# A change to a kernel

A Trainium2 kernel in Tile for eight cores. Each change is traced through the code before it is run; then its result is given, and at the end why.

## The inputs

From the reference program:

~~~python
kernel_name = 'mk_xattn_ffn_d1_seqx_r4_b990bf'
~~~

The reference program's inputs, by name, type and shape, before any split over the cores:

~~~text
x: bfloat16 [4, 512, 512]
ctx_2048: bfloat16 [4, 1024, 512]
L0_xattn_Wq: bfloat16 [512, 512]
L0_xattn_Wg: bfloat16 [512, 512]
L0_xattn_bg: bfloat16 [512]
L0_xattn_Wkv: bfloat16 [1024, 512]
L0_xattn_Wo: bfloat16 [512, 512]
L0_ffn_Wr: bfloat16 [512, 8]
L0_ffn_We: bfloat16 [8, 512, 512]
L0_ffn_be: bfloat16 [8, 512]
~~~

## The kernel

This version passes the check below.

~~~python
import contextlib
from concourse import bass, mybir
from concourse.libnrt import (
    PhysicalAddress,
    get_dma_mask_from_physical,
    logical_to_physical_core_id,
)
BF = mybir.dt.bfloat16
F32 = mybir.dt.float32
AF = mybir.ActivationFunctionType
ALU = mybir.AluOpType
WARM = 20
def input_shard_spec():
    return {
        "x": (("core_a", "core_b"), "hbm", None),
        "ctx_2048": (("core_a", "core_b"), "hbm", None),
        "L0_xattn_Wq": (("core_b", "hbm"), None),
        "L0_xattn_Wg": (("core_b", "hbm"), None),
        "L0_xattn_Wo": (("core_a", "core_b", "hbm"), None),
    }
def kernel(tc, ins, outs):
    ET = mybir.EngineType
    with tc.manual_schedule(engines={ET.PE, ET.Activation, ET.DVE, ET.SP, ET.Pool}):
        _body(tc, ins, outs)
def _body(tc, ins, outs):
    nc = tc.nc
    out = outs[0]
    x, ctx = ins["x"], ins["ctx_2048"]
    Wq, Wg, bg = ins["L0_xattn_Wq"], ins["L0_xattn_Wg"], ins["L0_xattn_bg"]
    Wkv, Wo = ins["L0_xattn_Wkv"], ins["L0_xattn_Wo"]
    Wr, We, be = ins["L0_ffn_Wr"], ins["L0_ffn_We"], ins["L0_ffn_be"]
    groups = [list(range(8))]
    with (
        tc.sbuf_pool(name="const", bufs=1) as cp,
        tc.sbuf_pool(name="work", bufs=2) as wp,
        tc.psum_pool(name="ps", bufs=4) as pp,
        contextlib.ExitStack() as es,
    ):
        def mm_tile(shape, name):
            return pp.tile(shape, F32, tag="mm", bufs=4, name=name)
        def tp_tile(shape, name, dt=BF):
            return pp.tile(shape, dt, tag="tp", bufs=2, name=name)
        ctx_sb = cp.tile([128, 4, 512], BF, name="ctx_sb")
        wkv_sb = cp.tile([128, 8, 512], BF, name="wkv_sb")
        x_sb = cp.tile([128, 2, 512], BF, name="x_sb")
        w2_sb = cp.tile([128, 2, 512], BF, name="w2_sb")
        wo_sb = cp.tile([64, 512], BF, name="wo_sb")
        we_sb = [cp.tile([128, 4, 512], BF, name=f"we_sb{e}") for e in range(8)]
        wr_sb = cp.tile([128, 4, 8], BF, name="wr_sb")
        be_sb = cp.tile([16, 512], BF, name="be_sb")
        bg4 = cp.tile([4, 128], BF, name="bg4")
        def rows(ap):
            return ap.rearrange("(j p) d -> p j d", p=128)
        ctx_r, wkv_r = rows(ctx[0]), rows(Wkv)
        nc.scalar.dma_start(out=ctx_sb[:, 0, :], in_=ctx_r[:, 0, :])
        nc.sync.dma_start(out=wkv_sb[:, 0:2, :], in_=wkv_r[:, 0:2, :])
        nc.sync.dma_start(out=wkv_sb[:, 2:4, :], in_=wkv_r[:, 2:4, :])
        nc.scalar.dma_start(out=ctx_sb[:, 1, :], in_=ctx_r[:, 1, :])
        nc.sync.dma_start(out=wkv_sb[:, 4:6, :], in_=wkv_r[:, 4:6, :])
        nc.sync.dma_start(out=wkv_sb[:, 6:8, :], in_=wkv_r[:, 6:8, :])
        nc.sync.dma_start(out=ctx_sb[:, 2:4, :], in_=ctx_r[:, 2:4, :])
        nc.sync.dma_start(out=w2_sb[:, 0, :], in_=Wq[:, :])
        nc.sync.dma_start(out=w2_sb[:, 1, :], in_=Wg[:, :])
        nc.sync.dma_start(out=wo_sb[:], in_=Wo[:, :])
        nc.sync.dma_start(out=x_sb[:], in_=rows(x[0]))
        nc.sync.dma_start(out=bg4[:], in_=bg.rearrange("(g p) -> g p", p=128))
        nc.sync.dma_start(out=wr_sb[:], in_=rows(Wr))
        def load_expert(e, after=None):
            ld = nc.sync.dma_start(out=we_sb[e][:], in_=rows(We[e]))
            if after is not None:
                tc.add_manual_dep(
                    ld.ins, after.ins.name,
                    mybir.DependencyInfo(mybir.DependencyClass.Sync, mybir.DependencyReason.DATA),
                    reason="the exchange goes first on the DMA engines")
        ident = cp.tile([128, 128], BF, name="ident")
        ones = cp.tile([128, 128], BF, name="ones")
        mhalf = cp.tile([128, 1], F32, name="mhalf")
        nc.vector.memset(ones[:], 1.0)
        nc.vector.memset(mhalf[:], -0.5)
        nc.gpsimd.affine_select(
            out=ident[:], in_=ones[:], compare_op=ALU.is_equal, fill=0.0, base=0,
            pattern=[[-1, 128]], channel_multiplier=1,
        )
        bd = cp.tile([128, 4, 128], BF, name="bd")
        ksc = cp.tile([128, 64], BF, name="ksc")
        nc.vector.memset(bd[:], 0.0)
        nc.vector.memset(ksc[:], 0.0)
        va = [cp.tile([128, 16, 33], BF, name=f"va{s}") for s in range(4)]
        for s in range(4):
            nc.gpsimd.memset(va[s][:, :, 32:33], 1.0)
        zero8 = cp.tile([128, 8], F32, name="zero8")
        nc.vector.memset(zero8[:], 0.0)
        nmean_w = cp.tile([128, 1], BF, name="nmean_w")
        nc.vector.memset(nmean_w[:], -1.0 / 512.0)
        nc.gpsimd.memset(be_sb[:], 0.0)
        nc.sync.dma_start(out=be_sb[0:8, :], in_=be[:, :])
        sel = cp.tile([16, 8, 128], BF, name="sel")
        nc.gpsimd.tensor_copy(out=sel[:], in_=ident[0:16, 8:16].unsqueeze(2).to_broadcast([16, 8, 128]))
        load_expert(0)
        load_expert(1)
        warm = mm_tile([128, 128], "warm")
        for _ in range(WARM):
            nc.tensor.matmul(warm[:], lhsT=ones[:], rhs=ones[:], start=True, stop=True)
        dve_pid = nc.vector.partition_id()
        def evac(eng, dst, src):
            if eng == "v":
                nc.vector.tensor_copy(out=dst, in_=src)
            else:
                nc.scalar.copy(out=dst, in_=src)
        def transpose_pair(w_nat, ot0, wT, col0):
            ps = pp.tile([128, 4, 256], BF, tag="mm", bufs=4, name="w_ps")
            for o in range(2):
                for dt in range(4):
                    nc.tensor.transpose(
                        ps[:, dt, o * 128 : o * 128 + 128], w_nat[:, ot0 + o, dt * 128 : dt * 128 + 128], ident[:])
            evac("v", wT[:, 0:2, col0 : col0 + 256], ps[:, 0:2, :])
            evac("a", wT[:, 2:4, col0 : col0 + 256], ps[:, 2:4, :])
        def transpose_rows(src, dst, eng):
            ps = tp_tile([128, 4, 128], "tp_ps")
            for dt in range(4):
                nc.tensor.transpose(ps[:, dt, :], src[:, dt * 128 : dt * 128 + 128], ident[:])
            evac(eng, dst, ps[:])
        chunks = [(0, 0, 512), (1, 0, 256), (1, 256, 256)]
        wall = cp.tile([128, 8, 772], BF, name="wall")
        kva = cp.tile([128, 8, 132], BF, name="kva")
        allr = [cp.tile([128, 7, n], BF, name=f"allr{c}") for c, (t, f0, n) in enumerate(chunks)]
        cc = es.enter_context(tc.collective(
            replica_groups=groups, shared_outs=[wall[:], kva[:]] + [a[:] for a in allr], sems=2 + len(chunks)))
        wkT = cp.tile([128, 4, 512], BF, name="wkT")
        wvT = cp.tile([128, 4, 512], BF, name="wvT")
        ctxT = [cp.tile([128, 4, 128], BF, name=f"ctxT{s}") for s in range(4)]
        kvpool = tc.psum_pool(name="kvpool", bufs=1)
        kp_ = kvpool.__enter__()
        kvps = kp_.tile([128, 4, 33], F32, name="kvps")
        def k_mm(s):
            kp = mm_tile([128, 512], "kp")
            for dt in range(4):
                nc.tensor.matmul(kp[:], lhsT=ctxT[s][:, dt, :], rhs=wkT[:, dt, :], start=dt == 0, stop=dt == 3)
            return kp
        def k_ev(kp):
            ek = wp.tile([128, 512], BF, name="ek")
            nc.scalar.activation(ek[:], kp[:], AF.Exp)
            rk = wp.tile([128, 512], BF, name="rk")
            nc.vector.tensor_scalar(out=rk[:], in0=ek[:], scalar1=1.0, scalar2=None, op0=ALU.min)
            kf = wp.tile([128, 512], BF, name="kf", bufs=4)
            nc.vector.scalar_tensor_tensor(out=kf[:], in0=kp[:], scalar=0.0, in1=rk[:], op0=ALU.max, op1=ALU.add)
            return kf
        def v_tile(s):
            vp = mm_tile([128, 16, 32], "vp")
            for dt in range(4):
                nc.tensor.matmul(vp[:], lhsT=ctxT[s][:, dt, :], rhs=wvT[:, dt, :], start=dt == 0, stop=dt == 3)
            nc.scalar.copy(out=va[s][:, :, 0:32], in_=vp[:])
        def kv_acc(s, kf):
            for g in range(4):
                for j in range(4):
                    h = 4 * g + j
                    nc.tensor.matmul(
                        kvps[32 * j : 32 * j + 32, g, :], lhsT=kf[:, h * 32 : h * 32 + 32], rhs=va[s][:, h, :],
                        start=(s == 0 and g == 0), stop=(s == 3), skip_group_check=True,
                    )
        def stats(src):
            st = wp.tile([128, 6], F32, name="bn_st")
            nc.vector.bn_stats(out=st[:], in_=src)
            mv = wp.tile([128, 2], F32, name="bn_mv")
            nc.vector.bn_aggr(out=mv[:], in_=st[:])
            return mv
        def rstd(mv):
            ve = wp.tile([128, 1], F32, name="bn_ve")
            nc.gpsimd.tensor_scalar_add(ve[:], mv[:, 1:2], 1e-5)
            rs = wp.tile([128, 1], F32, name="bn_rs")
            nc.gpsimd.tensor_tensor(out=rs[:], in0=ve[:], in1=mhalf[:], op=ALU.pow)
            return rs
        transpose_pair(wkv_sb, 0, wkT, 0)
        transpose_rows(ctx_sb[:, 0, :], ctxT[0][:], "a")
        transpose_pair(wkv_sb, 2, wkT, 256)
        transpose_rows(ctx_sb[:, 1, :], ctxT[1][:], "a")
        transpose_pair(wkv_sb, 4, wvT, 0)
        kp0 = k_mm(0)
        transpose_pair(wkv_sb, 6, wvT, 256)
        w1_sb = cp.tile([128, 512], BF, name="w1_sb")
        nc.vector.tensor_copy(out=w1_sb[:], in_=w2_sb[:, bass.ds(dve_pid // 4, 1), :].rearrange("p o f -> p (o f)"))
        kf0 = k_ev(kp0)
        kp1 = k_mm(1)
        v_tile(0)
        transpose_rows(ctx_sb[:, 2, :], ctxT[2][:], "a")
        wsend = cp.tile([128, 772], BF, name="wsend")
        wps = tp_tile([128, 768], "wps")
        for dt in range(4):
            nc.tensor.transpose(
                wps[:, dt * 128 : dt * 128 + 128],
                w1_sb[:, dt * 128 : dt * 128 + 128], ident[:])
        for dt in range(4):
            nc.tensor.transpose(
                wps[:, 512 + dt * 64 : 576 + dt * 64], wo_sb[:, dt * 128 : dt * 128 + 128], ident[0:64, 0:64])
        wms = tp_tile([128, 4], "wms", F32)
        for dt in range(4):
            nc.tensor.matmul(
                wms[:, dt : dt + 1], lhsT=wo_sb[:, dt * 128 : dt * 128 + 128], rhs=nmean_w[0:64, :], start=True, stop=True)
        nc.vector.tensor_copy(out=wsend[:, 0:768], in_=wps[:])
        nc.vector.tensor_copy(out=wsend[:, 768:772], in_=wms[:])
        inc = cc.remote_dma_broadcast_einops(wall[:], wsend[:], remote_sem=cc.sems[0], repeat="R p f -> S p R f")
        cc.wait_inc(cc.sems[0], inc, acquire=[wall[:]])
        load_expert(2, cc.last_trigger)
        kf1 = k_ev(kp1)
        transpose_rows(ctx_sb[:, 3, :], ctxT[3][:], "v")
        mvs_x = [stats(x_sb[:, t, :]) for t in range(2)]
        rss_x = [rstd(mv) for mv in mvs_x]
        nmx8 = []
        for t in range(2):
            nm = wp.tile([128, 1], F32, name="nmx8")
            nc.vector.tensor_scalar(out=nm[:], in0=mvs_x[t][:, 0:1], scalar1=-0.125, scalar2=None, op0=ALU.mult)
            nmx8.append(nm)
        v_tile(1)
        kp2 = k_mm(2)
        kv_acc(0, kf0)
        xns = []
        for t in range(2):
            xn = wp.tile([128, 512], BF, name="xn")
            nc.vector.tensor_scalar(out=xn[:], in0=x_sb[:, t, :], scalar1=mvs_x[t][:, 0:1], scalar2=rss_x[t][:], op0=ALU.subtract, op1=ALU.mult)
            xns.append(xn)
        kf2 = k_ev(kp2)
        kp3 = k_mm(3)
        v_tile(2)
        kv_acc(1, kf1)
        kf3 = k_ev(kp3)
        v_tile(3)
        xnT = cp.tile([128, 4, 256], BF, name="xnT")
        transpose_rows(xns[0][:], xnT[:, :, 0:128], "a")
        kv_acc(2, kf2)
        transpose_rows(xns[1][:], xnT[:, :, 128:256], "v")
        kv_acc(3, kf3)
        kvc = cp.tile([128, 4, 33], BF, name="kvc")
        nc.vector.tensor_copy(out=kvc[:], in_=kvps[:])
        kvpool.__exit__(None, None, None)
        inc = cc.remote_dma_broadcast_einops(
            kva[:], kvc[:].rearrange("p g e -> p (g e)"), remote_sem=cc.sems[1], repeat="R p f -> S p R f")
        cc.wait_inc(cc.sems[1], inc, acquire=[kva[:]])
        load_expert(3, cc.last_trigger)
        for e in range(4, 8):
            load_expert(e)
        bgT = cp.tile([128, 4], F32, name="bgT")
        bps = tp_tile([128, 4], "bps")
        nc.tensor.transpose(bps[:], bg4[:], ident[0:4, 0:4])
        nc.scalar.mul(bgT[:], bps[:], 0.5)
        qf = cp.tile([128, 4, 256], BF, name="qf")
        th = cp.tile([128, 4, 256], BF, name="th")
        def q_proj(g2):
            qp = mm_tile([128, 2, 256], "qp")
            for gg in range(2):
                g = g2 * 2 + gg
                for dt in range(4):
                    nc.tensor.matmul(qp[:, gg, :], lhsT=wall[:, g, dt * 128 : dt * 128 + 128], rhs=xnT[:, dt, :], start=dt == 0, stop=dt == 3)
            return qp
        def q_exp(qp):
            eq = wp.tile([128, 2, 256], BF, name="eq")
            nc.scalar.activation(eq[:], qp[:], AF.Exp)
            return eq
        def q_phi(g2, qp, eq):
            rq = wp.tile([128, 2, 256], BF, name="rq")
            nc.vector.tensor_scalar(out=rq[:], in0=eq[:], scalar1=1.0, scalar2=None, op0=ALU.min)
            nc.vector.scalar_tensor_tensor(out=qf[:, 2 * g2 : 2 * g2 + 2, :], in0=qp[:], scalar=0.0, in1=rq[:], op0=ALU.max, op1=ALU.add)
        def g_proj(g2):
            gp = mm_tile([128, 2, 256], "gp")
            for gg in range(2):
                g = g2 * 2 + gg
                for dt in range(4):
                    nc.tensor.matmul(gp[:, gg, :], lhsT=wall[:, 4 + g, dt * 128 : dt * 128 + 128], rhs=xnT[:, dt, :], start=dt == 0, stop=dt == 3)
            for gg in range(2):
                g = g2 * 2 + gg
                nc.scalar.activation(th[:, g, :], gp[:, gg, :], AF.Tanh, bias=bgT[:, g : g + 1], scale=0.5)
        qp0 = q_proj(0)
        qp1 = q_proj(1)
        eq0, eq1 = q_exp(qp0), q_exp(qp1)
        q_phi(0, qp0, eq0)
        g_proj(0)
        kvs = cp.tile([128, 4, 33], BF, name="kvs")
        pair = (dve_pid // 2) * 2
        nc.vector.tensor_tensor(
            out=kvs[:].rearrange("p g e -> p (g e)"), in0=kva[:, bass.ds(pair, 1), :].rearrange("p o f -> p (o f)"),
            in1=kva[:, bass.ds(pair + 1, 1), :].rearrange("p o f -> p (o f)"), op=ALU.add)
        for j in range(4):
            p = slice(32 * j, 32 * j + 32)
            nc.vector.tensor_copy(
                out=ksc[p, j : j + 61 : 20], in_=kvs[p, :, 32:33].rearrange("p g o -> p (g o)"))
        q_phi(1, qp1, eq1)
        for j in range(4):
            p = slice(32 * j, 32 * j + 32)
            evac("v" if j < 2 else "a", bd[p, :, 32 * j : 32 * j + 32], kvs[p, :, 0:32])
        g_proj(1)
        oppool = tc.psum_pool(name="oppool", bufs=1)
        op_ = oppool.__enter__()
        ops = [op_.tile([128, 512], F32, name=f"op{t}") for t in range(2)]
        agT = [cp.tile([128, 4, 128], BF, name=f"agT{t}") for t in range(2)]
        dn = tp_tile([128, 2, 16], "dn", F32)
        for t in range(2):
            for g in range(4):
                nc.tensor.matmul(dn[:, t, :], lhsT=qf[:, g, t * 128 : t * 128 + 128], rhs=ksc[:, g * 16 : g * 16 + 16], start=g == 0, stop=g == 3)
        de = wp.tile([128, 32], F32, name="de")
        nc.vector.tensor_scalar(out=de[:], in0=dn[:].rearrange("p t h -> p (t h)"), scalar1=1e-6, scalar2=2.0, op0=ALU.add, op1=ALU.mult)
        zr = wp.tile([128, 32], BF, name="zr")
        with nc.allow_low_precision("z is a matmul operand"):
            nc.vector.reciprocal(out=zr[:], in_=de[:])
        zx = [wp.tile([128, 512], BF, name=f"zx{t}") for t in range(2)]
        for t in range(2):
            nc.scalar.copy(
                out=zx[t][:].rearrange("p (h e) -> p h e", e=32),
                in_=zr[:, t * 16 : t * 16 + 16].unsqueeze(2).to_broadcast([128, 16, 32]))
        tgs = []
        def att_num(t):
            ts = slice(t * 128, t * 128 + 128)
            num = mm_tile([128, 4, 128], "num")
            for g in range(4):
                nc.tensor.matmul(num[:, g, :], lhsT=bd[:, g, :], rhs=qf[:, g, ts], start=True, stop=True)
            tg = wp.tile([128, 4, 128], F32, name="tg")
            nc.vector.scalar_tensor_tensor(out=tg[:], in0=th[:, :, ts], scalar=1.0, in1=num[:], op0=ALU.add, op1=ALU.mult)
            tgs.append(tg)
        def att_z(t):
            nc.tensor.matmul(ops[t][:], lhsT=ident[:], rhs=x_sb[:, t, :], start=True, stop=False, skip_group_check=True)
            zb = mm_tile([128, 4, 128], "zb")
            for g in range(4):
                nc.tensor.matmul(zb[:, g, :], lhsT=zx[t][:, g * 128 : g * 128 + 128], rhs=ident[:], start=True, stop=True)
            nc.vector.tensor_tensor(out=agT[t][:], in0=tgs[t][:], in1=zb[:], op=ALU.mult)
        att_num(0)
        att_num(1)
        att_z(0)
        att_z(1)
        mvs, rss, hls, x2Ts, loTs, lgs = {}, {}, {}, {}, {}, {}
        def o_proj(t):
            op = ops[t][:]
            for g in range(4):
                nc.tensor.matmul(
                    op.rearrange("p (r o) -> p r o", o=64), lhsT=agT[t][:, g, :],
                    rhs=wall[:, :, 512 + g * 64 : 576 + g * 64], start=False, stop=g == 3, skip_group_check=True)
        nmeans = {}
        def mean(t):
            mm = tp_tile([128, 8], "mm8", F32)
            for g in range(4):
                nc.tensor.matmul(mm[:], lhsT=agT[t][:, g, :], rhs=wall[:, :, 768 + g], start=g == 0, stop=g == 3)
            nmean = wp.tile([128, 1], F32, name="nmean")
            junk = wp.tile([128, 8], F32, name="junk8")
            nc.vector.scalar_tensor_tensor(
                out=junk[:], in0=mm[:], scalar=nmx8[t][:], in1=zero8[:], op0=ALU.add, op1=ALU.add, accum_out=nmean[:])
            nmeans[t] = nmean
        def ln2_hi(t):
            hi = wp.tile([128, 512], BF, name="hi")
            nc.scalar.activation(hi[:], ops[t][:], AF.Identity, bias=nmeans[t][:], scale=1.0)
            hls[t] = hi
        def ln2_stats(t):
            mvs[t] = stats(ops[t][:])
            rss[t] = rstd(mvs[t])
        def ln2_lo(t):
            lo = wp.tile([128, 512], BF, name="lo")
            nc.vector.scalar_tensor_tensor(
                out=lo[:], in0=ops[t][:], scalar=mvs[t][:, 0:1], in1=hls[t][:], op0=ALU.subtract, op1=ALU.subtract)
            return lo
        def x2_tr(t, src, dst, eng):
            d = wp.tile([128, 4, 128], BF, name=dst)
            transpose_rows(src[:], d[:], eng)
            return d
        def logits(t):
            lg = tp_tile([128, 8], "lg", F32)
            for dt in range(4):
                nc.tensor.matmul(lg[:], lhsT=x2Ts[t][:, dt, :], rhs=wr_sb[:, dt, :], start=dt == 0, stop=False)
            for dt in range(4):
                nc.tensor.matmul(lg[:], lhsT=loTs[t][:, dt, :], rhs=wr_sb[:, dt, :], start=False, stop=dt == 3)
            lgs[t] = lg
        gts, gbs = {}, {}
        def router(t):
            lg, rs = lgs[t], rss[t]
            ls = wp.tile([128, 8], F32, name="ls")
            nc.vector.tensor_scalar(out=ls[:], in0=lg[:], scalar1=rs[:], scalar2=None, op0=ALU.mult)
            m8 = wp.tile([128, 8], F32, name="m8")
            nc.vector.max(out=m8[:], in_=ls[:])
            nm = wp.tile([128, 1], F32, name="nm")
            nc.vector.tensor_scalar(out=nm[:], in0=m8[:, 0:1], scalar1=-1.0, scalar2=None, op0=ALU.mult)
            ex = wp.tile([128, 8], F32, name="ex")
            nc.scalar.activation(ex[:], ls[:], AF.Exp, bias=nm[:], scale=1.0)
            yield
            nc.vector.memset(m8[:, 2:8], 3.0e38)
            mr = wp.tile([128, 8], F32, name="mr")
            nc.vector.match_replace(out=mr[:], in_to_replace=m8[:], in_values=ls[:], imm_value=-3.0e38)
            ge = wp.tile([128, 8], F32, name="ge")
            sm = wp.tile([128, 1], F32, name="sm")
            nc.vector.scalar_tensor_tensor(out=ge[:], in0=mr[:], scalar=-2.9e38, in1=ex[:], op0=ALU.is_lt, op1=ALU.mult, accum_out=sm[:])
            yield
            rsm = wp.tile([128, 1], F32, name="rsm")
            nc.vector.reciprocal(out=rsm[:], in_=sm[:])
            g16 = wp.tile([128, 16], BF, name="g16")
            gt = wp.tile([128, 8], F32, name="gt")
            if t == 0:
                nc.vector.tensor_scalar(out=gt[:], in0=ge[:], scalar1=rsm[:], scalar2=rs[:], op0=ALU.mult, op1=ALU.mult)
            nc.vector.tensor_scalar(out=g16[:, 0:8], in0=ge[:], scalar1=rsm[:], scalar2=None, op0=ALU.mult)
            nc.vector.tensor_scalar(out=g16[:, 8:16], in0=ge[:], scalar1=rsm[:], scalar2=rs[:], op0=ALU.mult, op1=ALU.mult)
            gts[t], gbs[t] = gt, g16
            yield
        def gates_tr(t):
            gtp = tp_tile([16, 128], "gtp")
            nc.tensor.transpose(gtp[:], gbs[t][:], ident[:])
            gT = wp.tile([16, 128], BF, name="gT")
            nc.scalar.copy(out=gT[:], in_=gtp[:])
            gTs[t] = gT
        def bias_acc(t):
            nc.tensor.matmul(ops[t][:], lhsT=gTs[t][:], rhs=be_sb[:], start=False, stop=False, skip_group_check=True)
        gTs, gbcs, gxs = {}, [cp.tile([128, 8, 128], BF, name=f"gbc{t}") for t in range(2)], {}
        def spread(t, h):
            gp = tp_tile([128, 4, 128], "gbp", F32)
            for e in range(4):
                nc.tensor.matmul(gp[:, e, :], lhsT=sel[:, 4 * h + e, :], rhs=gTs[t][:], start=True, stop=True)
            nc.scalar.copy(out=gbcs[t][:, 4 * h : 4 * h + 4, :], in_=gp[:])
        def scale_in(t, e):
            gx = wp.tile([128, 4, 128], BF, name="gx", bufs=12)
            nc.vector.tensor_tensor(
                out=gx[:], in0=x2Ts[t][:], in1=gbcs[t][:, e, :].unsqueeze(1).to_broadcast([128, 4, 128]), op=ALU.mult)
            gxs[t, e] = gx
        def acc_mm(t, e, f0=0, n=512):
            for dt in range(4):
                nc.tensor.matmul(
                    ops[t][:, f0 : f0 + n], lhsT=gxs[t, e][:, dt, :], rhs=we_sb[e][:, dt, f0 : f0 + n],
                    start=False, stop=(e == 7 and dt == 3), skip_group_check=True)
        res = [cp.tile([128, n], BF, name=f"res{c}") for c, (t, f0, n) in enumerate(chunks)]
        chain = []
        def exp_mm(e):
            ep = mm_tile([128, 512], "ep")
            for dt in range(4):
                nc.tensor.matmul(ep[:], lhsT=x2Ts[0][:, dt, :], rhs=we_sb[e][:, dt, :], start=dt == 0, stop=dt == 3)
            return ep
        def exp_evac(e, ep):
            acc = wp.tile([128, 512], F32, name="acc", bufs=3)
            if e == 0:
                nc.vector.tensor_scalar(out=acc[:], in0=ep[:], scalar1=gts[0][:, 0:1], scalar2=None, op0=ALU.mult)
            else:
                nc.vector.scalar_tensor_tensor(
                    out=acc[:], in0=ep[:], scalar=gts[0][:, e : e + 1], in1=chain[-1][:], op0=ALU.mult, op1=ALU.add)
            chain.append(acc)
        mean(0)
        o_proj(0)
        ln2_hi(0)
        mean(1)
        o_proj(1)
        ln2_hi(1)
        ln2_stats(0)
        x2Ts[0] = x2_tr(0, hls[0], "x2T", "v")
        lo0 = ln2_lo(0)
        ep0 = exp_mm(0)
        ln2_stats(1)
        lo1 = ln2_lo(1)
        loTs[0] = x2_tr(0, lo0, "loT", "a")
        x2Ts[1] = x2_tr(1, hls[1], "x2T", "a")
        ep1 = exp_mm(1)
        logits(0)
        r0, r1 = router(0), router(1)
        for _ in range(3):
            next(r0)
        loTs[1] = x2_tr(1, lo1, "loT", "a")
        ep2 = exp_mm(2)
        logits(1)
        exp_evac(0, ep0)
        ep3 = exp_mm(3)
        gates_tr(0)
        next(r1)
        bias_acc(0)
        spread(0, 1)
        exp_evac(1, ep1)
        next(r1)
        ep4 = exp_mm(4)
        scale_in(0, 5)
        next(r1)
        scale_in(0, 6)
        scale_in(0, 7)
        exp_evac(2, ep2)
        exp_evac(3, ep3)
        exp_evac(4, ep4)
        acc_mm(0, 5)
        gates_tr(1)
        acc_mm(0, 6)
        bias_acc(1)
        spread(1, 0)
        spread(1, 1)
        acc_mm(0, 7)
        acc1 = wp.tile([128, 256], F32, name="acc1")
        nc.scalar.copy(out=acc1[:], in_=ops[1][:, 256:512])
        for e in range(4):
            scale_in(1, e)
        nc.vector.tensor_tensor(out=res[0][:], in0=ops[0][:], in1=chain[-1][:], op=ALU.add)
        for e in range(4, 8):
            scale_in(1, e)
        for e in range(8):
            acc_mm(1, e, 0, 256)
        nc.vector.tensor_copy(out=res[1][:], in_=ops[1][:, 0:256])
        ep = mm_tile([128, 256], "epl")
        for e in range(8):
            for dt in range(4):
                nc.tensor.matmul(
                    ep[:], lhsT=gxs[1, e][:, dt, :], rhs=we_sb[e][:, dt, 256:512],
                    start=(e == 0 and dt == 0), stop=(e == 7 and dt == 3))
        nc.vector.tensor_tensor(out=res[2][:], in0=ep[:], in1=acc1[:], op=ALU.add)
        for arm in tc.SwitchCoreId([mybir.EngineType.Pool], n=512):
            rank = arm.logical % 8
            root = logical_to_physical_core_id(arm.logical - rank, arm.node_id_4, trn_type="TRN2")
            pa = PhysicalAddress.from_phys(root, node_id=arm.node_id_4)
            if rank:
                mask = get_dma_mask_from_physical(arm.pa.phys, root)
                for c in range(len(chunks)):
                    cc.remote_dma(allr[c][:, rank - 1, :], res[c][:], remote_sem=cc.sems[2 + c],
                                  pid=pa.pnc, routing_id=pa.rid, dma_engine_mask=mask)
            else:
                cc.wait_entry_barrier(synchronizes=[a[:] for a in allr])
                masks = [
                    get_dma_mask_from_physical(
                        logical_to_physical_core_id(arm.logical + r, arm.node_id_4, trn_type="TRN2"), root)
                    for r in range(1, 8)
                ]
                tot = sum(bin(m).count("1") for m in masks)
                for c in range(len(chunks)):
                    cc.wait_inc(cc.sems[2 + c], tot, acquire=[allr[c][:]])
        es.close()
        o_r = out.rearrange("b (h t p) f -> p (b h) t f", h=2, t=2, p=128)
        pid = nc.partition_id()
        with tc.If(pid == 0):
            for c, (t, f0, n) in enumerate(chunks):
                nc.sync.dma_start(out=o_r[:, 0, t, f0 : f0 + n], in_=res[c][:])
                nc.sync.dma_start(out=o_r[:, 1:8, t, f0 : f0 + n], in_=allr[c][:])
        oppool.__exit__(None, None, None)
~~~

## The check

Each version is built for the chip and then run in the instruction-level simulator with its race detector on. The run must end, and the outputs must be finite and agree with the reference within bounds. A version can fail by a data race, a semaphore race, a deadlock, NaN or inf, wrong values, a read of memory that it has not written, or a refusal by the build. The simulator fills memory that was never written with NaN and refuses most reads of bytes that still belong to an earlier tile. Tile gives a tile its slot at its first write; tiles of one tag take their slots in the order in which the code first writes them, while other ready work may be reordered; a deadlock over slots is found when the kernel is built.

## Change 1, to the kernel above

~~~diff
--- before.py
+++ after.py
@@ -10,6 +10,7 @@
 AF = mybir.ActivationFunctionType
 ALU = mybir.AluOpType
 WARM = 20
+EPS2_HI = 134.0 * 2.0**-26
 def input_shard_spec():
     return {
         "x": (("core_a", "core_b"), "hbm", None),
@@ -92,6 +93,11 @@
         nc.vector.memset(zero8[:], 0.0)
         nmean_w = cp.tile([128, 1], BF, name="nmean_w")
         nc.vector.memset(nmean_w[:], -1.0 / 512.0)
+        eps_parts = []
+        for i, v in enumerate((EPS2_HI, 2e-6 - EPS2_HI)):
+            ep_ = cp.tile([1, 32], BF, name=f"eps_part{i}")
+            nc.vector.memset(ep_[:], v)
+            eps_parts.append(ep_)
         nc.gpsimd.memset(be_sb[:], 0.0)
         nc.sync.dma_start(out=be_sb[0:8, :], in_=be[:, :])
         sel = cp.tile([16, 8, 128], BF, name="sel")
@@ -120,7 +126,7 @@
             for dt in range(4):
                 nc.tensor.transpose(ps[:, dt, :], src[:, dt * 128 : dt * 128 + 128], ident[:])
             evac(eng, dst, ps[:])
-        chunks = [(0, 0, 512), (1, 0, 256), (1, 256, 256)]
+        chunks = [(0, 0, 512), (1, 0, 256), (1, 256, 128), (1, 384, 128)]
         wall = cp.tile([128, 8, 772], BF, name="wall")
         kva = cp.tile([128, 8, 132], BF, name="kva")
         allr = [cp.tile([128, 7, n], BF, name=f"allr{c}") for c, (t, f0, n) in enumerate(chunks)]
@@ -183,6 +189,9 @@
         kp1 = k_mm(1)
         v_tile(0)
         transpose_rows(ctx_sb[:, 2, :], ctxT[2][:], "a")
+        kf1 = k_ev(kp1)
+        transpose_rows(ctx_sb[:, 3, :], ctxT[3][:], "v")
+        v_tile(1)
         wsend = cp.tile([128, 772], BF, name="wsend")
         wps = tp_tile([128, 768], "wps")
         for dt in range(4):
@@ -201,16 +210,13 @@
         inc = cc.remote_dma_broadcast_einops(wall[:], wsend[:], remote_sem=cc.sems[0], repeat="R p f -> S p R f")
         cc.wait_inc(cc.sems[0], inc, acquire=[wall[:]])
         load_expert(2, cc.last_trigger)
-        kf1 = k_ev(kp1)
-        transpose_rows(ctx_sb[:, 3, :], ctxT[3][:], "v")
         mvs_x = [stats(x_sb[:, t, :]) for t in range(2)]
         rss_x = [rstd(mv) for mv in mvs_x]
         nmx8 = []
         for t in range(2):
-            nm = wp.tile([128, 1], F32, name="nmx8")
+            nm = wp.tile([128, 1], F32, name=f"nmx8{t}")
             nc.vector.tensor_scalar(out=nm[:], in0=mvs_x[t][:, 0:1], scalar1=-0.125, scalar2=None, op0=ALU.mult)
             nmx8.append(nm)
-        v_tile(1)
         kp2 = k_mm(2)
         kv_acc(0, kf0)
         xns = []
@@ -221,13 +227,13 @@
         kf2 = k_ev(kp2)
         kp3 = k_mm(3)
         v_tile(2)
+        xnT = cp.tile([128, 4, 256], BF, name="xnT")
+        transpose_rows(xns[0][:], xnT[:, :, 0:128], "a")
         kv_acc(1, kf1)
         kf3 = k_ev(kp3)
         v_tile(3)
-        xnT = cp.tile([128, 4, 256], BF, name="xnT")
-        transpose_rows(xns[0][:], xnT[:, :, 0:128], "a")
+        transpose_rows(xns[1][:], xnT[:, :, 128:256], "a")
         kv_acc(2, kf2)
-        transpose_rows(xns[1][:], xnT[:, :, 128:256], "v")
         kv_acc(3, kf3)
         kvc = cp.tile([128, 4, 33], BF, name="kvc")
         nc.vector.tensor_copy(out=kvc[:], in_=kvps[:])
@@ -259,19 +265,23 @@
             rq = wp.tile([128, 2, 256], BF, name="rq")
             nc.vector.tensor_scalar(out=rq[:], in0=eq[:], scalar1=1.0, scalar2=None, op0=ALU.min)
             nc.vector.scalar_tensor_tensor(out=qf[:, 2 * g2 : 2 * g2 + 2, :], in0=qp[:], scalar=0.0, in1=rq[:], op0=ALU.max, op1=ALU.add)
-        def g_proj(g2):
-            gp = mm_tile([128, 2, 256], "gp")
-            for gg in range(2):
-                g = g2 * 2 + gg
+        def g_mm(g2, ggs, gp=None):
+            gp = gp or mm_tile([128, 2, 256], "gp")
+            for gg in ggs:
                 for dt in range(4):
-                    nc.tensor.matmul(gp[:, gg, :], lhsT=wall[:, 4 + g, dt * 128 : dt * 128 + 128], rhs=xnT[:, dt, :], start=dt == 0, stop=dt == 3)
+                    nc.tensor.matmul(
+                        gp[:, gg, :], lhsT=wall[:, 4 + g2 * 2 + gg, dt * 128 : dt * 128 + 128], rhs=xnT[:, dt, :],
+                        start=dt == 0, stop=dt == 3)
+            return gp
+        def g_tanh(g2, gp):
             for gg in range(2):
                 g = g2 * 2 + gg
                 nc.scalar.activation(th[:, g, :], gp[:, gg, :], AF.Tanh, bias=bgT[:, g : g + 1], scale=0.5)
+        def g_proj(g2):
+            g_tanh(g2, g_mm(g2, [0, 1]))
         qp0 = q_proj(0)
         qp1 = q_proj(1)
         eq0, eq1 = q_exp(qp0), q_exp(qp1)
-        q_phi(0, qp0, eq0)
         g_proj(0)
         kvs = cp.tile([128, 4, 33], BF, name="kvs")
         pair = (dve_pid // 2) * 2
@@ -280,29 +290,32 @@
             in1=kva[:, bass.ds(pair + 1, 1), :].rearrange("p o f -> p (o f)"), op=ALU.add)
         for j in range(4):
             p = slice(32 * j, 32 * j + 32)
-            nc.vector.tensor_copy(
-                out=ksc[p, j : j + 61 : 20], in_=kvs[p, :, 32:33].rearrange("p g o -> p (g o)"))
+            nc.vector.tensor_scalar(
+                out=ksc[p, j : j + 61 : 20], in0=kvs[p, :, 32:33].rearrange("p g o -> p (g o)"),
+                scalar1=2.0, scalar2=None, op0=ALU.mult)
+        q_phi(0, qp0, eq0)
         q_phi(1, qp1, eq1)
         for j in range(4):
             p = slice(32 * j, 32 * j + 32)
             evac("v" if j < 2 else "a", bd[p, :, 32 * j : 32 * j + 32], kvs[p, :, 0:32])
-        g_proj(1)
+        gp1 = g_mm(1, [0])
         oppool = tc.psum_pool(name="oppool", bufs=1)
         op_ = oppool.__enter__()
         ops = [op_.tile([128, 512], F32, name=f"op{t}") for t in range(2)]
         agT = [cp.tile([128, 4, 128], BF, name=f"agT{t}") for t in range(2)]
         dn = tp_tile([128, 2, 16], "dn", F32)
         for t in range(2):
+            for i, ep_ in enumerate(eps_parts):
+                nc.tensor.matmul(dn[:, t, :], lhsT=ones[0:1, :], rhs=ep_[:, 0:16], start=i == 0, stop=False)
             for g in range(4):
-                nc.tensor.matmul(dn[:, t, :], lhsT=qf[:, g, t * 128 : t * 128 + 128], rhs=ksc[:, g * 16 : g * 16 + 16], start=g == 0, stop=g == 3)
-        de = wp.tile([128, 32], F32, name="de")
-        nc.vector.tensor_scalar(out=de[:], in0=dn[:].rearrange("p t h -> p (t h)"), scalar1=1e-6, scalar2=2.0, op0=ALU.add, op1=ALU.mult)
+                nc.tensor.matmul(dn[:, t, :], lhsT=qf[:, g, t * 128 : t * 128 + 128], rhs=ksc[:, g * 16 : g * 16 + 16], start=False, stop=g == 3)
         zr = wp.tile([128, 32], BF, name="zr")
         with nc.allow_low_precision("z is a matmul operand"):
-            nc.vector.reciprocal(out=zr[:], in_=de[:])
+            nc.vector.reciprocal(out=zr[:], in_=dn[:].rearrange("p t h -> p (t h)"))
+        g_tanh(1, g_mm(1, [1], gp1))
         zx = [wp.tile([128, 512], BF, name=f"zx{t}") for t in range(2)]
         for t in range(2):
-            nc.scalar.copy(
+            (nc.vector.tensor_copy, nc.scalar.copy)[t](
                 out=zx[t][:].rearrange("p (h e) -> p h e", e=32),
                 in_=zr[:, t * 16 : t * 16 + 16].unsqueeze(2).to_broadcast([128, 16, 32]))
         tgs = []
@@ -321,13 +334,13 @@
                 nc.tensor.matmul(zb[:, g, :], lhsT=zx[t][:, g * 128 : g * 128 + 128], rhs=ident[:], start=True, stop=True)
             nc.vector.tensor_tensor(out=agT[t][:], in0=tgs[t][:], in1=zb[:], op=ALU.mult)
         att_num(0)
+        att_z(0)
         att_num(1)
-        att_z(0)
         att_z(1)
         mvs, rss, hls, x2Ts, loTs, lgs = {}, {}, {}, {}, {}, {}
-        def o_proj(t):
+        def o_proj(t, gs=range(4)):
             op = ops[t][:]
-            for g in range(4):
+            for g in gs:
                 nc.tensor.matmul(
                     op.rearrange("p (r o) -> p r o", o=64), lhsT=agT[t][:, g, :],
                     rhs=wall[:, :, 512 + g * 64 : 576 + g * 64], start=False, stop=g == 3, skip_group_check=True)
@@ -367,18 +380,16 @@
         gts, gbs = {}, {}
         def router(t):
             lg, rs = lgs[t], rss[t]
-            ls = wp.tile([128, 8], F32, name="ls")
-            nc.vector.tensor_scalar(out=ls[:], in0=lg[:], scalar1=rs[:], scalar2=None, op0=ALU.mult)
             m8 = wp.tile([128, 8], F32, name="m8")
-            nc.vector.max(out=m8[:], in_=ls[:])
+            nc.vector.max(out=m8[:], in_=lg[:])
             nm = wp.tile([128, 1], F32, name="nm")
-            nc.vector.tensor_scalar(out=nm[:], in0=m8[:, 0:1], scalar1=-1.0, scalar2=None, op0=ALU.mult)
+            nc.vector.tensor_scalar(out=nm[:], in0=m8[:, 0:1], scalar1=rs[:], scalar2=-1.0, op0=ALU.mult, op1=ALU.mult)
             ex = wp.tile([128, 8], F32, name="ex")
-            nc.scalar.activation(ex[:], ls[:], AF.Exp, bias=nm[:], scale=1.0)
+            nc.scalar.activation(ex[:], lg[:], AF.Exp, bias=nm[:], scale=rs[:])
             yield
             nc.vector.memset(m8[:, 2:8], 3.0e38)
             mr = wp.tile([128, 8], F32, name="mr")
-            nc.vector.match_replace(out=mr[:], in_to_replace=m8[:], in_values=ls[:], imm_value=-3.0e38)
+            nc.vector.match_replace(out=mr[:], in_to_replace=m8[:], in_values=lg[:], imm_value=-3.0e38)
             ge = wp.tile([128, 8], F32, name="ge")
             sm = wp.tile([128, 1], F32, name="sm")
             nc.vector.scalar_tensor_tensor(out=ge[:], in0=mr[:], scalar=-2.9e38, in1=ex[:], op0=ALU.is_lt, op1=ALU.mult, accum_out=sm[:])
@@ -436,10 +447,11 @@
         o_proj(0)
         ln2_hi(0)
         mean(1)
-        o_proj(1)
+        o_proj(1, [0, 1])
+        x2Ts[0] = x2_tr(0, hls[0], "x2T", "a")
+        o_proj(1, [2, 3])
         ln2_hi(1)
         ln2_stats(0)
-        x2Ts[0] = x2_tr(0, hls[0], "x2T", "v")
         lo0 = ln2_lo(0)
         ep0 = exp_mm(0)
         ln2_stats(1)
@@ -448,10 +460,10 @@
         x2Ts[1] = x2_tr(1, hls[1], "x2T", "a")
         ep1 = exp_mm(1)
         logits(0)
+        loTs[1] = x2_tr(1, lo1, "loT", "a")
         r0, r1 = router(0), router(1)
         for _ in range(3):
             next(r0)
-        loTs[1] = x2_tr(1, lo1, "loT", "a")
         ep2 = exp_mm(2)
         logits(1)
         exp_evac(0, ep0)
@@ -487,13 +499,15 @@
         for e in range(8):
             acc_mm(1, e, 0, 256)
         nc.vector.tensor_copy(out=res[1][:], in_=ops[1][:, 0:256])
-        ep = mm_tile([128, 256], "epl")
-        for e in range(8):
-            for dt in range(4):
-                nc.tensor.matmul(
-                    ep[:], lhsT=gxs[1, e][:, dt, :], rhs=we_sb[e][:, dt, 256:512],
-                    start=(e == 0 and dt == 0), stop=(e == 7 and dt == 3))
-        nc.vector.tensor_tensor(out=res[2][:], in0=ep[:], in1=acc1[:], op=ALU.add)
+        for c in range(2, len(chunks)):
+            _, f0, n = chunks[c]
+            ep = mm_tile([128, n], "epl")
+            for e in range(8):
+                for dt in range(4):
+                    nc.tensor.matmul(
+                        ep[:], lhsT=gxs[1, e][:, dt, :], rhs=we_sb[e][:, dt, f0 : f0 + n],
+                        start=(e == 0 and dt == 0), stop=(e == 7 and dt == 3))
+            nc.vector.tensor_tensor(out=res[c][:], in0=ep[:], in1=acc1[:, f0 - 256 : f0 - 256 + n], op=ALU.add)
         for arm in tc.SwitchCoreId([mybir.EngineType.Pool], n=512):
             rank = arm.logical % 8
             root = logical_to_physical_core_id(arm.logical - rank, arm.node_id_4, trn_type="TRN2")
~~~

### Trace

1. The hunks in order.
- `EPS2_HI` is added, with two `cp` tiles `eps_part0/1` of [1,32] BF.
- `chunks` grows to four entries, so `allr`, `res` and the semaphores (2+4=6) follow.
- `k_ev(kp1)`, the `ctxT[3]` transpose and `v_tile(1)` move above `wps`. `nmx8` becomes two names.
- The two `xnT` transposes move up, and the second evacuates on "a".
- `g_proj` is split into `g_mm` and `g_tanh`. `q_phi(0)` moves below the `kvs` work. `ksc` is doubled.
- `gp1` is filled in two halves around `dn`. `dn` takes the eps matmuls, `de` goes, and `zx[0]` moves to VectorE.
- `att_z(0)` goes ahead of `att_num(1)`. `o_proj(1)` is split around `x2_tr(0)`.
- `router` reads `lg` (PSUM, tag `tp`) directly, and `ls` goes. `loTs[1]` moves above the router.
- The last chunk loop makes two `epl` tiles.

2. Does the new eps path give the old denominator? 134·2^-26 = 1.99676e-6, and 134 fits in 8 significant bits, so bf16 holds it exactly. The rest, about 3.2e-9, rounds negligibly. Each memset precedes its reads, and `name=f"eps_part{i}"` keeps the tiles apart in the one-buffer pool. `ksc` now holds 2·ksum, exact in bf16, so `dn` = 2d + 2e-6, equal to the old `(d + 1e-6) * 2`. Columns `j : j + 61 : 20` are 20g+j = 16g + (4g+j), as before.

3. Are those matmuls legal? `lhsT=ones[0:1, :]` is [1,128] and `rhs=ep_[:, 0:16]` is [1,16], giving [128,16] in fp32 PSUM. Flags for t=0: start on i=0, then five matmuls with start=False, the last with stop. For t=1 the start clears the whole bank's written bits, as the Trainium skill's PSUM page states, but t=0 is already complete by then and its data stays. The same engine mixes K=1 with K=128 from row 0; `bias_acc` (K=16) already mixes row counts in a bank that K=128 matmuls write.

4. `gp1` in halves: g_mm(1,[0]) runs four matmuls into columns 0:256, start at dt=0 and stop at dt=3. After `dn`, g_mm(1,[1],gp1) starts on columns 256:512 and clears bits, not the finished data. `gp = gp or ...` takes the truth of a tile; the class is not printed, and nothing shown makes a non-empty tile false. Both tanh reads follow both halves in the code. No fault shown.

5. Could tag `mm` (4 slots) deadlock? Numbering first writes: warm 0, w_ps 1, 2, 3, kp0 4, w_ps 5, kp1 6, vp0 7, vp1 8, kp2 9, kp3 10, vp2 11, vp3 12, qp0 13, qp1 14, gp0 15, gp1 16, num0 17, zb0 18, num1 19, zb1 20, ep0–ep4 21–25, epl 26, 27. vp1, kp2 and kp3 take the slots of w_ps 5, kp0 and vp0, whose readers are all written above them. num0, zb0, num1 and zb1 take the slots of qp0, qp1, gp0 and gp1, and all their readers precede. ep4 needs ep0, evacuated by `exp_evac(0, ep0)`. The two epl tiles take the slots of ep1 and ep2, both evacuated. No cycle.

6. Tag `tp` (2 slots) is the harder one. From mm8: mm8_0, mm8_1, x2T0, loT0, x2T1, lg0, loT1, lg1, gtp0, gbp(0,1). lg1 takes loT1's slot, and gtp0 takes lg0's slot. lg0 is now held until `match_replace` in `router(0)`, but all three `next(r0)` stand before `logits(1)`. The `loTs[1]` transposes need x2T1's slot, freed by a ScalarE copy queued earlier.

7. gbp(0,1) takes gtp0's slot, freed by the ScalarE copy into `gT`, while lg1 is still held: `spread(0, 1)` is written before the second `next(r1)`, which holds lg1's `match_replace`. Is that a cycle? VectorE's order after the first `next(r1)` is `exp_evac(1, ep1)`, then `memset(m8...)`, then `match_replace`. `exp_evac(1)` needs ep1 and chain[0], both from earlier PE and DVE work; none of these need `spread`. ScalarE's read of lg1 (`ex`) precedes the gbp copy in its order and needs only `nm`. So PE need not wait at `spread` for lg1, and VectorE frees lg1 in its own order. It is no cycle: `spread` needs no slot of lg1, and `exp_evac(1, ep1)` needs no later PE result.

8. Does the direct read of `lg` create a bank conflict? `ex` (ScalarE) and `match_replace` (VectorE) both read the bank, and no data edge joins them, since only `ge` needs `ex`. The Trainium skill's PSUM page counts read against read as a collision. Tile's bank tracker orders any same-bank pair from two engines within one tensor, and `lg` is one tensor. The passing `transpose_pair` relies on exactly this: "v" and "a" copies from one `ps` bank with no data edge. It is closed by that tracker. Each instruction has one PSUM input, `m8` being SBUF.

9. Router values: rs is positive, so the top two of `lg` are the top two of the scaled logits. nm = -rs·max, and `activation(ex, lg, Exp, bias=nm, scale=rs)` gives the old exponent. `match_replace` compares `lg` with maxima taken from the same `lg`, so the matches are exact. The `m8` overwrite follows `nm` on the same engine.

10. `o_proj(1, [0, 1])`, `x2_tr(0)`, `o_proj(1, [2, 3])`: PE waits for `hi0`, which needs only nmean0 and ops[0]. All start=False after the identity matmul in `att_z(1)`, and stop falls at g=3. ScalarE's order hi0, x2T0 copy, hi1 has no loop. The `att_z(0)` move finds `tgs[0]` present, and `zx[0]` is written above it.

11. VectorE now waits for the `kva` exchange before `q_phi(0)`. The senders' `kvc` depends on `kvps` only, so no cross-core loop appears. The moved `kf1`, `ctxT[3]` and `v_tile(1)` read `ctx_sb`, `wvT` and `ctxT[1]`, all written above. `kf` has four buffers for four tiles. `kv_acc` still goes s=0 to 3.

12. Chunks: (1,256,128) and (1,384,128) cover 256:512. acc1 slices are 0:128 and 128:256. `len(chunks)`=4 drives sems[2..5], the sends, the waits and the output DMAs, and the wait total `tot` depends on the masks, not on n. Buffer bytes stay 7·512 per partition for that range and SBUF growth is small.

13. Weighing: nothing found fails on the printed lines. The riskiest new access is the pair of unjoined PSUM reads of `lg`, closed by the same-bank ordering, with the late lg1 release next, closed by VectorE's independent order. The forecast is a pass.

Verdict before the run: it passes the check (chance of passing: 85 in 100).

### Result

The version passed the check.

## Why change 1 passed

A near version deadlocked:

~~~text
concourse.bass_interp.DeadlockException: Deadlock detected!
Tile eps_part_158 (needed by I-159, InstMemset from kernel.py::99) is waiting for a slot of tag 'eps_part' (without tag= or offset=, a tile's tag is its name) of pool 'const' (bufs=1); all of that tag's slots are held by eps_part_156.
If the tiles on a line above must be live at the same time, raise bufs= for their tag or give some of them another tag.
Core 0, ins I-188, InstTensorLoad from kernel.py::110 deadlocked waiting for instruction I-159, InstMemset from kernel.py::99 to start in instruction I-188
[cut]
~~~

From that version to this one:

~~~diff
--- before.py
+++ after.py
@@ -95,6 +95,6 @@
         nc.vector.memset(nmean_w[:], -1.0 / 512.0)
         eps_parts = []
-        for v in (EPS2_HI, 2e-6 - EPS2_HI):
-            ep_ = cp.tile([1, 32], BF, name="eps_part")
+        for i, v in enumerate((EPS2_HI, 2e-6 - EPS2_HI)):
+            ep_ = cp.tile([1, 32], BF, name=f"eps_part{i}")
             nc.vector.memset(ep_[:], v)
             eps_parts.append(ep_)
@@ -215,5 +215,5 @@
         nmx8 = []
         for t in range(2):
-            nm = wp.tile([128, 1], F32, name="nmx8")
+            nm = wp.tile([128, 1], F32, name=f"nmx8{t}")
             nc.vector.tensor_scalar(out=nm[:], in0=mvs_x[t][:, 0:1], scalar1=-0.125, scalar2=None, op0=ALU.mult)
             nmx8.append(nm)
~~~

The change could most easily have broken at its two new constants. `cp` is opened with `bufs=1`, and without `tag=` a tile's tag is its name, as the message states. Both eps tiles must be live together: for each `t`, the loop `for i, ep_ in enumerate(eps_parts)` reads both into `dn`, so the first is read again at t=1, after the second was read at t=0.

`name=f"eps_part{i}"` gives two tags, hence one slot each, and both memsets can run. The near version named both `eps_part`. Its message says that `eps_part_158`, needed by memset I-159, waits for a slot held by `eps_part_156`. That slot cannot be freed before the t=1 read on TensorE, which stands behind the t=0 read of the second tile. I-159 therefore never starts. The reported I-188, an InstTensorLoad, waits on I-159; line 110 of that version, counted from the hunk headers, is `dve_pid = nc.vector.partition_id()`, which stands after the memset on the same engine. The build found the cycle, so no program resulted.

The other differing lines, the `nmx8` names, decide nothing: `wp` has `bufs=2`, and only two such tiles are made.

The trace in hindsight. The forecast was right. Step 2 decided it, by noting that `name=f"eps_part{i}"` "keeps the tiles apart in the one-buffer pool"; the near run confirms that this line is needed. Recounted: 134·2^-26 is 1.99676e-6, the remainder 3.2e-9, five matmuls follow the start for each `t`, and the `mm` tiles run from 0 to 27.

Step 4 left the truth value of a tile in `gp or mm_tile(...)` open, and steps 6 and 7 rest on which of the two `tp` slots `lg1` and gbp(0,1) take. The pass settles that the build accepts both places and that the detector found no race on `lg`; it says nothing about the chip. Step 13 ranked `lg` as riskiest, while the near version failed at the eps tiles.

To carry over. When a loop adds constant tiles to a pool with `bufs=1` and keeps them in a list for later reads, check that each live tile has its own name or tag, or that `bufs` covers them all.
